# A change to a kernel

A Trainium2 kernel in raw Bass. Each change is traced through the code before it is run; then its result is given, and at the end why.

## The inputs

From the reference program:

~~~python
kernel_name = 'mk_cond_seq_d4_seqx_r4_4664d1'
~~~

The reference program's inputs, by name, type and shape:

~~~text
x: float32 [16, 256, 256]
condB_dt: float32 [16]
itok_B_0_15: int32 [16]
condB_t: float32 [16]
itok_B_34_63: int32 [16]
fside_Bx16xSxS_0: float32 [16, 16, 256, 256]
mask_Bx1xSxS_bk0: bool [16, 1, 256, 256]
L0_cond_A_grid: float32 [2, 256, 256]
L0_cond_B_grid: float32 [3, 256, 256]
L1_cond_down_W: float32 [64, 256]
L1_cond_down_b: float32 [64]
L1_cond_up_W: float32 [256, 64]
L1_cond_up_b: float32 [256]
L1_cond_expert_W: float32 [16, 64, 64]
L1_cond_expert_b: float32 [16, 64]
L1_cond_domain_emb: float32 [16, 64]
L1_cond_ln_gamma: float32 [256]
L1_cond_ln_beta: float32 [256]
L2_cond_W1: float32 [128, 512]
L2_cond_b1: float32 [512]
L2_cond_W2: float32 [512, 512]
L2_cond_b2: float32 [512]
L2_cond_Wsc: float32 [512, 256]
L2_cond_bsc: float32 [256]
L2_cond_Wsh: float32 [512, 256]
L2_cond_bsh: float32 [256]
L2_cond_gamma: float32 [256, 256]
L2_cond_beta: float32 [256, 256]
L2_cond_W_in: float32 [256, 256]
L2_cond_b_in: float32 [256]
L2_cond_W_out: float32 [256, 256]
L2_cond_b_out: float32 [256]
L3_cond_W_ada: float32 [256, 512]
L3_cond_b_ada: float32 [512]
L3_cond_Wq: float32 [256, 256]
L3_cond_bq: float32 [256]
L3_cond_Wk: float32 [256, 256]
L3_cond_bk: float32 [256]
L3_cond_Wv: float32 [256, 256]
L3_cond_bv: float32 [256]
L3_cond_Wo: float32 [256, 256]
L3_cond_bo: float32 [256]
L3_cond_W1: float32 [256, 1024]
L3_cond_b1: float32 [1024]
L3_cond_W2: float32 [1024, 256]
L3_cond_b2: float32 [256]
L3_cond_g2: float32 [256]
L3_cond_beta2: float32 [256]
~~~

## The kernel

This version passes the check below. Parts that the changes do not touch are left out, as marked.

~~~python
from contextlib import ExitStack
import numpy as np
import concourse.bass as bass
from concourse import mybir
ALU = mybir.AluOpType
ACT = mybir.ActivationFunctionType
AXX = mybir.AxisListType.X
F32 = mybir.dt.float32
BF16 = mybir.dt.bfloat16
I32 = mybir.dt.int32
U8 = mybir.dt.uint8
P = 128
B, S, D = 16, 256, 256
PAIRS = B // 2
H, DH = 16, 16
A, E = 64, 16
EROW = 32
FF = 1024
FB = FF // P
C4 = 512
NC = 8
EPS = 1e-5
NEG = -1.0e30
BIG = 3.0e38
PAIR_W = 3 * DH
BATCH = 4
TILE = 32
CH = 2
NCH = 2 * H // CH
RING = 4
HALO = 32
LEAD = 1
HEADS = 2 * H
Q_PART = [2, 1, 0, 1, 0, 0]
K_PART = [0, 1, 2, 0, 1, 0]
Q_PLACE = [2 - part for part in Q_PART]
STACK_RUNS = [(0, 3), (3, 2), (5, 1)]
STACK = len(Q_PART) * DH
MAGIC = 12582912.0
# ... lines 40 to 43 left out
LAG_T, LAG_V = 2, 3
SLOTS = HEADS
TICKS = 4
HEAD_AT = {"scores": 0, "turn_p": 0, "times_v": 0.25, "finish_ctx": 0, "bias_and_max": 0, "copy_pt": 0, "exps": 0,
           "masks": 0}
AT = {"x4": (27.75, 46.25), "ctx_spread": (19.5, 40.5), "ctx": (19.75, 36.25), "ctx_scale": (19.5, 36.25),
# ... lines 50 to 64 left out
AT_FIRST = {"s_gelu": (3.25, 3.25), "s_sin": (0.25, 0.25), "s_se": (2.75, 2.75), "s_trig": (3.5, 3.5), "s_onehot": (4, 4),
# ... lines 66 to 69 left out
            "x1": (5.75, 12), "relu": (4.25, 7), "x1_turn": (4.75, 16.5), "x1T": (5, 7.25), "res1": (5.75, 13.75),
            "down": (6.25, 16.75), "hid": (5.75, 7.5), "expert": (6.5, 17.5), "expT": (6.5, 7.75), "up": (8.5, 18),
            "xs": (6.75, 15.5), "inv0": (10.25, 16), "x2": (7.25, 15.75), "stat0": (8, 22), "avg0": (9.25, 25),
            "var0": (10.25, 24), "inv1": (10.75, 31.5), "x2_turn": (12, 25), "aff0": (11.75, 24.5),
            "x2b": (13.5, 34.5), "y0": (6.75, 30.5), "w_in": (16, 28.75), "z": (13.25, 27.5), "avg1": (17, 29.5),
            "var1": (14.75, 30), "inv2": (15.75, 35.75), "aff1": (15, 32), "y1": (8, 32), "w_out": (20.5, 34.5),
            "x3": (18.5, 35), "inv3": (20.25, 43.5), "xn3": (20.5, 37.75), "x3_turn": (22.5, 38.25), "x4T": (22, 38),
            "q": (22.5, 40), "qf": (28, 39.75), "q_split": (22.25, 40.25), "q_out": (28, 40.75), "k": (22.5, 40.75),
            "kf": (28, 40.5), "k_split": (22.25, 41), "k_out": (29, 42.75), "v": (28.5, 43.25), "V": (25.75, 44)}
AT_LAST = {"ctx_spread": (23.25, 35.25), "ctx": (20.5, 41.25), "ctx_scale": (20.5, 38.5), "wo": (22, 46),
           "x5": (22, 48.5), "inv5": (33.75, 45), "hn": (23.75, 53), "hn_turn": (24.25, 50.5), "hT": (23.5, 40),
           "x5b": (37.25, 73), "w1": ((25.75, 26, 27.5, 29.25), (51.75, 54.75, 59.5, 71.5)),
           "h1": ((24.75, 25.5, 27.25, 29), (47.5, 47.75, 54.25, 54.75)),
           "ff": ((24.25, 26.5, 29.5, 30.5), (54.5, 54.5, 58.25, 65)),
           "w2": ((31.25, 37, 47, 48.25), (67, 73.25, 75.75, 77.5)), "out": (55.25, 70), "store": (57, 68.75)}
SP_AT = {"front": (0, 7), "stacks": (1, 2, 9, 11), "mask": 6, "rows": (12, 3)}
END = 2 * SLOTS
STEPS = FB // 2
GROUP = 8
GROUPS = HEADS // GROUP
BATCHES = HEADS // BATCH
ORDER = [0, 2, 4, 6, 1, 3, 5, 7]
PR = 2
SIG = 1.702
WARM = {"begin": 50, "s_h2": 6, ("down", 0): 2, ("expert", 0): 2, ("up", 0): 2, ("avg0", 0): 4, ("w_in", 0): 10,
        ("w_out", 0): 6, ("x3_turn", 0): 14, ("q", 0): 3}
def wait_alone(eng, sem, value):
    eng.wait_ge(sem, value)
    eng.nop(nofuse=True)
def window(ap, offset, dims):
    first = list(ap.ap[0])
    return bass.AP(ap.tensor, ap.offset + offset, [first] + [list(d) for d in dims])
def adapter_to_attention_kernel(nc, i, out):
    with ExitStack() as keep:
        def sb(name, shape, dt=F32):
            return keep.enter_context(nc.sbuf_tensor(name, shape, dt))
        def sem(name):
            return keep.enter_context(nc.semaphore(name))
        ident = sb("ident", [P, P])
# ... lines 109 to 124 left out
        wq, wk, wv, wo = (sb(n, [P, 2, D]) for n in ("wq", "wk", "wv", "wo"))
# ... lines 126 to 136 left out
        rows_dram = nc.dram_tensor("rows_dram", [B, 2 * D], F32, kind="Internal").ap()
        eb = sb("eb", [P, B])
        dt_row = sb("dt_row", [P, B])
        sel_dram = nc.dram_tensor("sel_dram", [B, A, A], F32, kind="Internal").ap()
        part_dram = nc.dram_tensor("part_dram", [2, 2, 3, D, S], BF16, kind="Internal").ap()
# ... lines 142 to 158 left out
        F = sb("F", [P, 4, D])
        bufs = sb("front", [P, 2, 9, 2, D])
        p_a0, p_b0, p_b1, p_b2, p_u, p_w, X1, X3, x1 = ([bufs[:, b, n] for b in range(2)] for n in range(9))
# ... lines 162 to 184 left out
        V = sb("V", [P, 4, H // 2, PAIR_W])
# ... lines 186 to 190 left out
        PT = sb("PT", [P, BATCH, 2, S])
        rsum = sb("rsum", [P, GROUPS, 2, GROUP])
        rinv = sb("rinv", [P, GROUPS, 2, GROUP])
        tanh = sb("tanh", [P, 2 * S])
        ctxU = sb("ctxU", [P, 2, 2 * S])
        ctxT = sb("ctxT", [P, 2, 2 * S])
        spread = tanh
        rows = tanh[0:B, :]
        h2_raw = tanh[:, 0:P]
        cond_raw = tanh[:, P:3 * P]
        x5 = sb("x5", [P, 4, D])
        x5b = x5
        end_ffT = qs[:, 0:H * S].bitcast(F32).rearrange("p (f n) -> p f n", f=FB)
        etab = qs[0:EROW + 1, :].bitcast(F32)
        sel = ks[:, 0:4 * 512].bitcast(F32)
        cW1 = PT[:, 0, :, :].rearrange("p c s -> p (c s)")
        gA1, halfA = (PT[:, n, :, :] for n in (1, 2))
        cW2 = ffT[:, :, :].rearrange("p (c x) s -> p c (x s)", x=2)
        cWsc = x5
        cWsh = ctxU[:, :, :].rearrange("p c (x s) -> p (c x) s", x=2)
        cWada = ctxT
        stats = sb("stats", [P, 4, 6])
# ... lines 213 to 223 left out
        G, SP_, TP = (keep.enter_context(nc.psum_tensor(n, [P, 2, 512], F32))
                      for n in ("G", "scores_ps", "PT_ps"))
        CP, FP = (keep.enter_context(nc.psum_tensor(n, [P, 512], F32)) for n in ("ctx_ps", "ff_ps"))
        Gt = G[:, :, :].rearrange("p c (t n) -> p (c t) n", t=2)
        GF = [G[:, b, :].rearrange("p (c s) -> p c s", c=2) for b in range(2)]
        Ft = FP[:, :].rearrange("p (t n) -> p t n", t=2)
        SB, TB = ([x[:, b, :].rearrange("p (t n) -> p t n", t=2) for b in range(2)] for x in (SP_, TP))
        END_W1 = [TB[0], TB[1], SB[1], GF[0]]
        END_W2 = [GF[1][:, 0, :], SB[0][:, 1, :]]
# ... lines 233 to 260 left out
        mstat_ok, mstat_mm, mstat_read, affine_ok, y_ok, var_ok, rstd_ok, stored = (
            [sem(f"{n}{b}") for b in range(2)]
            for n in ("mstat_ok", "mstat_mm", "mstat_read", "affine_ok", "y_ok", "var_ok", "rstd_ok", "stored"))
        back_var_ok, back_rstd_ok = sem("back_var_ok"), sem("back_rstd_ok")
        part_written = [[sem(f"{n}_written{b}") for b in range(2)] for n in "qk"]
        stack_loaded = [sem(f"stack_loaded{n}") for n in range(4)]
        mask_ok, identb_ok = sem("mask_ok"), sem("identb_ok")
        score_mm, biased, prob_ok, pt_tr, pt_ok, pv_mm, ctx_ok = (
            sem(n) for n in ("score_mm", "biased", "prob_ok", "pt_tr", "pt_ok", "pv_mm", "ctx_ok"))
        ctx_tr, spread_ok, ctxT_ok, wo_mm, x5_ok, hn_ok, hn_tr, hT_ok = (
            sem(n) for n in ("ctx_tr", "spread_ok", "ctxT_ok", "wo_mm", "x5_ok", "hn_ok", "hn_tr", "hT_ok"))
        x5b_ok, w1_mm, tanh_ok, ff_ok, w2_mm, out_ok = (
            sem(n) for n in ("x5b_ok", "w1_mm", "tanh_ok", "ff_ok", "w2_mm", "out_ok"))
        done = {n: sem(f"{n}_links") for n in ("front", "back")}
        x_in = i["x"].rearrange("(i b) (c p) y -> i p (b c) y", b=2, p=P)
        x_out = out.rearrange("(i b) (c p) y -> i p (b c) y", b=2, p=P)
        mask_in = i["mask_Bx1xSxS_bk0"].rearrange("(i b) o (c p) k -> i p (b o c) k", b=2, p=P)
        side_in = i["fside_Bx16xSxS_0"].rearrange("(i b) h (c p) k -> i p (b h c) k", b=2, p=P)
        sel_in = sel_dram.rearrange("b a o -> a b o")
        sel_out = sel_dram.rearrange("b a o -> b (a o)").rearrange("b (k t x) -> t b k x", k=2, t=4)
        part_out = part_dram.rearrange("w b j (c p) n -> w b p j c n", p=P)
        part_in = part_dram.rearrange("w b j (d h) n -> w b (j d) h n", h=H)
        def mat(name):
            return i[name].rearrange("(c p) n -> p c n", p=P)
        def grid(name, m):
            return i[name][m].rearrange("(c p) y -> p c y", p=P)
        def bc(ap, n):
            return window(ap, 0, [[0, n], list(ap.ap[1])])
        block = keep.enter_context(nc.Block())
        def ends(j, b):
            return j == PAIRS - 1 and b == 1
        def bank(step, j, b, m=0):
            if not ends(j, b):
                return Ft
            return END_W1[m] if step == "w1" else {"ctx": GF[0], "wo": GF[1], "hn": SB[0]}[step]
        def k_bank(j, b):
            return Ft if j == 0 and b == 0 else GF[b]
        def ff_at(j, b):
            return end_ffT if ends(j, b) else ffT
        def tanh_at(j, b, m):
            if not ends(j, b):
                return tanh[:, :]
            return bias[:, m % RING, 0:2, :].rearrange("p q k -> p (q k)")
        def ticks(count):
            return [n / TICKS for n in range(count * TICKS)]
        def run(eng, heads, front, back):
            def head(j, n, with_back):
                for name, part in heads.items():
                    if n % 1 == HEAD_AT[name]:
                        part(j, int(n), with_back)
            def turn(j, first=False, second=False, last=False):
                for n in ticks(SLOTS):
                    head(j, n, not first)
                    if not first and not second:
                        back(j - 2, n + 2 * SLOTS)
                    if not first:
                        back(j - 1, n + SLOTS)
                    back(j, n)
                    front(j, n + SLOTS)
                    if not last:
                        front(j + 1, n)
            for n in ticks(SLOTS):
                front(0, n)
            turn(0, first=True)
            turn(1, second=True)
            for j in range(2, PAIRS - 1):
                turn(j)
            turn(PAIRS - 1, last=True)
            for n in ticks(END):
                head(PAIRS - 1, n + HEADS, True)
                back(PAIRS - 2, n + 2 * SLOTS)
                back(PAIRS - 1, n + SLOTS)
        def slot(step, j, b):
            return (AT_FIRST if j == 0 and step in AT_FIRST else AT_LAST if j == PAIRS - 1 and step in AT_LAST else AT)[step][b]
        def seqs(step, j, n):
            return [b for b in range(2) if slot(step, j, b) == n]
        def once(step, j, n):
            return j == 0 and AT_FIRST[step][0] == n
        def pieces(step, j, n):
            return [(b, m) for b in range(2) for m in range(len(slot(step, j, b))) if slot(step, j, b)[m] == n]
        def later(j):
            return j > 0
        def head_at(n):
            b, slot = divmod(n, H)
            return b, slot // GROUP * GROUP + ORDER[slot % GROUP]
        def lagged(j, n, lag, with_back):
            if n >= lag:
                return (j, n - lag) if n - lag < HEADS else None
            return (j - 1, n - lag + HEADS) if with_back else None
        class Links:
            def __init__(self, eng, name):
                self.eng, self.name, self.n = eng, name, 0
            def __call__(self, ins, alone=False):
                self.n += 1
                ins.then_inc(done[self.name], 1)
                if alone:
                    wait_alone(self.eng, done[self.name], self.n)
                else:
                    self.eng.wait_ge(done[self.name], self.n)
        @block.sync
        def _(sp):
            def load_front(j, b):
                sp.dma_start(F[:, 2 * b:2 * b + 2, :], x_in[j, :, 2 * b:2 * b + 2, :]).then_inc(f_loaded[b], 16)
            def load_rows(j, b):
                seq = 2 * j + b
                sp.dma_start(ada[:, :], rows_dram[seq:seq + 1, :].partition_broadcast(P)).then_inc(ada_loaded[b], 16)
            def load_mask(j):
                sp.dma_start(mask_raw[:, :, :], mask_in[j]).then_inc(mask_loaded, 16)
            def load_stacks(j, b, g):
                mine = slice(g * GROUP, (g + 1) * GROUP)
                for w, order in enumerate((Q_PLACE, K_PART)):
                    if g == 0:
                        wait_alone(sp, part_written[w][b], (j + 1) * 16)
                    for s, count in STACK_RUNS:
                        src = part_in[w, b, order[s] * DH:(order[s] + count) * DH, mine]
                        sp.dma_start(stacks[w][s * DH:(s + count) * DH, b, mine, :], src
                                     ).then_inc(stack_loaded[2 * b + g], 16)
            def turn(j, first, last):
                for c in range(NCH):
                    for b in range(2):
                        if c == SP_AT["front"][b] and not last:
                            wait_alone(sp, x1_pre, LEAD + 2 * j + b + 1)
                            load_front(j + 1, b)
                        for g in range(2):
                            if c == SP_AT["stacks"][2 * b + g]:
                                if not first:
                                    wait_alone(sp, score_mm, (j - 1) * HEADS + b * H + (g + 1) * GROUP)
                                load_stacks(j, b, g)
                    if c == SP_AT["rows"][1]:
# ... lines 390 to 455 left out
        def _(pool):
            def next_mask(j, b):
                pool.wait_ge(mask_loaded, (j + 1) * 16)
                if later(j):
                    pool.wait_ge(score_mm, (j - 1) * HEADS + (b + 1) * H)
                pool.nop(nofuse=True)
                half = slice(2 * b, 2 * b + 2)
                nc.gpsimd.tensor_scalar(mask_add[:, half, :], mask_raw[:, half, :], NEG, None, ALU.mult).then_inc(mask_ok, 1)
            def inv_std(v, r, v_ok, r_ok, count):
                pool.wait_ge(v_ok, count)
                nc.gpsimd.tensor_tensor(r, v, half_neg[:, 0:r.shape[1]], ALU.pow).then_inc(r_ok, 1)
            def front(j, n):
                def inv(b, m, k):
                    inv_std(var[:, b, 0:m], rstd[:, b, 0:m], var_ok[b], rstd_ok[b], 4 * j + k + 1)
                for b in seqs("prods_p", j, n):
                    pool.wait_ge(f_loaded[b], (j + 1) * 16)
                    if later(j):
                        pool.wait_ge(part_written[0][b], j * 16)
                        pool.wait_ge(part_written[1][b], j * 16)
                    else:
                        pool.wait_ge(gA0_in, 16)
                        pool.wait_ge(gB1_in, 16)
                    for dst, g in ((p_a0, gA0), (p_b1, gB1)):
                        nc.gpsimd.tensor_tensor(dst[b], F[:, 2 * b:2 * b + 2, :], g[:, :, :],
                                                ALU.mult).then_inc(prods, 1)
                if once("s_fill", j, n):
                    nc.gpsimd.memset(V[:, :, :, :], 0.0).then_inc(ones_set, 1)
                    nc.gpsimd.tensor_copy(identb[:, :], ident[:, :]).then_inc(identb_ok, 1)
                if once("s_mask", j, n):
                    next_mask(0, 0)
                    next_mask(0, 1)
                for b in seqs("res1", j, n):
                    if not later(j):
                        pool.wait_ge(adapter_loaded, 6 * 16)
                    pool.wait_ge(x1_ok, 2 * j + b + 1)
                    nc.gpsimd.tensor_tensor(res1[b], x1[b], bc(up_b[:, :], 2), ALU.add).then_inc(res1_ok, 1)
                for b in seqs("inv0", j, n):
                    inv(b, 2, 0)
                for b in seqs("inv1", j, n):
                    inv(b, 1, 1)
                for b in seqs("x2b", j, n):
                    if not later(j):
                        pool.wait_ge(film_loaded, 4 * 16)
                    pool.wait_ge(x2_ok, 2 * j + b + 1)
                    nc.gpsimd.tensor_tensor(x2b[b], x2[b], bc(b_out[:, :], 2), ALU.add).then_inc(x2b_ok, 1)
                for b in seqs("inv2", j, n):
                    inv(b, 1, 2)
                for b in seqs("inv3", j, n):
                    inv(b, 2, 3)
                for b in seqs("x4", j, n):
                    half = x4[:, 2 * b:2 * b + 2, :]
                    pool.wait_ge(ada_loaded[b], (j + 1) * 16)
                    pool.wait_ge(xn3_ok, 2 * j + b + 1)
                    if later(j):
                        pool.wait_ge(x5_ok, 2 * (j - 1) + b + 1)
                    nc.gpsimd.tensor_tensor(half, xn3[b], bc(ada[:, 0:D], 2), ALU.mult).then_inc(x4_ok, 1)
                    pool.wait_ge(x4_ok, 2 * (2 * j + b) + 1)
                    nc.gpsimd.tensor_tensor(half, half, bc(ada[:, D:2 * D], 2), ALU.add).then_inc(x4_ok, 1)
            def back(j, n):
                for b in seqs("ctx_spread", j, n):
                    pool.wait_ge(ctx_ok, LEAD + GROUPS * j + GROUPS // 2 * (b + 1))
                    if b or later(j):
                        pool.wait_ge(ff_ok, (2 * j + b) * STEPS)
                    pool.nop(nofuse=True)
                    nc.gpsimd.tensor_copy(spread[:, :], window(rinv[:, 2 * b, :, :], 0, [[1, 4 * GROUP], [0, DH]])
                                          ).then_inc(spread_ok, 1)
                for b in seqs("inv5", j, n):
                    inv_std(back_var[:, 2 * b:2 * b + 2, 0], back_rstd[:, 2 * b:2 * b + 2, 0], back_var_ok,
                            back_rstd_ok, 2 * j + b + 1)
                for b in seqs("x5b", j, n):
                    if not later(j):
                        pool.wait_ge(back_loaded, 7 * 16)
                    pool.wait_ge(hn_ok, 2 * j + b + 1)
                    half = slice(2 * b, 2 * b + 2)
                    nc.gpsimd.tensor_tensor(x5b[:, half, :], x5[:, half, :], bc(b2[:, :], 2), ALU.add).then_inc(x5b_ok, 1)
            def masks(j, n, with_back):
                last = j == PAIRS - 1
                if n == AT["mask"][0] and not last and n < SLOTS:
                    next_mask(j + 1, 0)
                if n == AT["mask"][1] and with_back:
                    next_mask(j, 1)
            nc.gpsimd.memset(ident[:, :], 0.0).then_inc(idn, 1)
            pool.wait_ge(idn, 1)
            nc.gpsimd.affine_select(out=ident[:, :], in_=ident[:, :], compare_op=ALU.not_equal, fill=1.0,
                                    base=0, pattern=[[-1, P]], channel_multiplier=1).then_inc(const_set, 1)
            nc.gpsimd.memset(mean_mat[:, :], 1.0 / P).then_inc(const_set, 1)
            nc.gpsimd.memset(half_neg[:, :], -0.5).then_inc(const_set, 1)
            nc.gpsimd.memset(zero_eps[:, 0:1], 0.0).then_inc(const_set, 1)
            nc.gpsimd.memset(zero_eps[:, 1:2], EPS).then_inc(const_set, 1)
            pool.wait_ge(const_set, 5)
            run(pool, {"masks": masks}, front, back)
        @block.vector
        def _(dve):
            link, link_b = Links(dve, "front"), Links(dve, "back")
            def row_stats(link, src, st, m, v, v_ok):
                tiles = src.shape[1]
                for t in range(tiles):
                    ins = nc.vector.bn_stats(out=st[:, t, :], in_=src[:, t, :])
                link(ins, alone=True)
                for t in range(tiles):
                    ins = nc.vector.bn_aggr(out=m[:, t, :], in_=st[:, t, :])
                link(ins)
                nc.vector.tensor_scalar(v, m[:, :, 1], EPS, None, ALU.add).then_inc(v_ok, 1)
            def row_norm(dst, src, m, r):
                for t in range(src.shape[1]):
                    ins = nc.vector.tensor_scalar(dst[:, t, :], src[:, t, :], m[:, t, 0:1], r[:, t:t + 1],
                                                  ALU.subtract, ALU.mult)
                return ins
            def whole_stats(link, b, x):
                for c in range(2):
                    ins = nc.vector.bn_stats(out=stats[:, 2 * b + c, :], in_=x[:, c, :])
                link(ins, alone=True)
                link(nc.vector.bn_aggr(out=ms[:, b, :], in_=stats[:, 2 * b:2 * b + 2, :].rearrange("p c n -> p (c n)")))
                mean, square = ms[:, b, 0:1], ms[:, b, 1:2]
                nc.vector.scalar_tensor_tensor(out=square, in0=mean, scalar=mean, in1=square,
                                               op0=ALU.mult, op1=ALU.add).then_inc(mstat_ok[b], 1)
            def whole_var(link, b, count):
                dve.wait_ge(mstat_mm[b], count)
                nc.vector.tensor_tensor(gs[:, b, :], G[:, b, 0:2], zero_eps[:, :], ALU.add).then_inc(mstat_read[b], 1)
                dve.wait_ge(mstat_read[b], count)
                link(nc.vector.tensor_tensor(nmr[:, b:b + 1], gs[:, b, 0:1], gs[:, b, 0:1], ALU.mult))
                nc.vector.tensor_tensor(var[:, b, 0:1], gs[:, b, 1:2], nmr[:, b:b + 1], ALU.subtract).then_inc(var_ok[b], 1)
            def affine(link, dst, src, b):
                link(nc.vector.scalar_tensor_tensor(out=dst, in0=src, scalar=gs[:, b, 0:1], in1=gammaT[:, :, :],
                                                    op0=ALU.subtract, op1=ALU.mult))
                nc.vector.scalar_tensor_tensor(out=dst, in0=dst, scalar=rstd[:, b, 0:1], in1=betaT[:, :, :],
                                               op0=ALU.mult, op1=ALU.add).then_inc(affine_ok[b], 1)
            inner, left, right = slice(1, D - 1), slice(0, D - 2), slice(2, D)
            def front(j, n):
# ... lines 585 to 730 left out
                for b in seqs("xn3", j, n):
                    mine = slice(2 * b, 2 * b + 2)
                    dve.wait_ge(rstd_ok[b], 4 * j + 4)
                    row_norm(xn3[b], x3[b], mv[:, mine, :], rstd[:, b, :]).then_inc(xn3_ok, 1)
                for w in range(2):
                    for b in seqs(("q_split", "k_split")[w], j, n):
# ... lines 737 to 744 left out
                for b in seqs("V", j, n):
                    dve.wait_ge(qkv_mm[2], 2 * j + b + 1)
                    if later(j):
                        dve.wait_ge(pv_mm, LEAD + (j - 1) * BATCHES + (b + 1) * BATCHES // 2)
                    else:
                        dve.wait_ge(ones_set, 1)
                        dve.wait_ge(qkv_loaded, 7 * 16)
                    for t in range(2):
                        ins = nc.vector.tensor_tensor(
                            window(V[:, :, :, :], (2 * b + t) * (H // 2) * PAIR_W, [[PAIR_W, H // 2], [2 * DH, 2], [1, DH]]),
                            GF[b][:, t, :].rearrange("p (i e d) -> p i e d", e=2, d=DH),
                            bv[:, :].rearrange("p (i e d) -> p i e d", e=2, d=DH), ALU.add)
                    ins.then_inc(V_ok, 1)
            def back(j, n):
                for b in seqs("ctx_scale", j, n):
                    mine = slice(b * S, (b + 1) * S)
                    dve.wait_ge(ctx_tr, 2 * j + b + 1)
                    nc.vector.tensor_tensor(ctxT[:, :, mine], bank("ctx", j, b), ctxU[:, :, mine], ALU.mult).then_inc(ctxT_ok, 1)
                for b in seqs("x5", j, n):
                    half = slice(2 * b, 2 * b + 2)
                    dve.wait_ge(wo_mm, LEAD + 2 * j + b + 1)
                    dve.wait_ge(x4_ok, 2 * (2 * j + b + 1))
                    if later(j):
                        dve.wait_ge(stored[b], 16 * j)
                    nc.vector.tensor_tensor(x5[:, half, :], bank("wo", j, b), x4[:, half, :], ALU.add).then_inc(x5_ok, 1)
                    dve.wait_ge(x5_ok, 2 * j + b + 1)
                    row_stats(link_b, x5[:, half, :], back_stats[:, half, :], back_mv[:, half, :],
                              back_var[:, half, 0], back_var_ok)
                for b in seqs("hn", j, n):
                    half = slice(2 * b, 2 * b + 2)
                    dve.wait_ge(back_rstd_ok, 2 * j + b + 1)
                    row_norm(ff_at(j, b)[:, 0:2, :], x5[:, half, :], back_mv[:, half, :], back_rstd[:, half, 0]).then_inc(hn_ok, 1)
                for b, m in pieces("ff", j, n):
                    dve.wait_ge(tanh_ok, (2 * j + b) * STEPS + m + 1)
                    pair = ff_at(j, b)[:, 2 * m:2 * m + 2, :].rearrange("p f n -> p (f n)")
                    nc.vector.scalar_tensor_tensor(out=pair, in0=tanh_at(j, b, m), scalar=1.0, in1=pair,
                                                   op0=ALU.add, op1=ALU.mult).then_inc(ff_ok, 1)
                for b in seqs("out", j, n):
                    dve.wait_ge(w2_mm, 2 * j + b + 1)
                    dve.wait_ge(x5b_ok, 2 * j + b + 1)
                    half = x5b[:, 2 * b:2 * b + 2, :]
                    if not ends(j, b):
                        nc.vector.tensor_tensor(half, Ft, half, ALU.add).then_inc(out_ok, 1)
                        continue
                    for t in range(2):
                        ins = nc.vector.tensor_tensor(half[:, t, :], END_W2[t], half[:, t, :], ALU.add)
                    ins.then_inc(out_ok, 1)
            def bias_and_max(j, n, with_back):
                if n >= HEADS:
                    return
                c = n // CH
                dve.wait_ge(bias_loaded[c % RING], (j * (NCH // RING) + c // RING + 1) * 16 * CH)
                dve.wait_ge(score_mm, j * HEADS + n + 1)
                dve.nop(nofuse=True)
                for q in range(2):
                    t = bias[:, c % RING, 2 * (n % CH) + q, :]
                    nc.vector.tensor_tensor_reduce(
                        out=t, in0=SP_[:, n % 2, q * S:(q + 1) * S],
                        in1=t, scale=-1.0, scalar=BIG,
                        op0=ALU.add, op1=ALU.min, accum_out=nmax[:, n, q:q + 1]).then_inc(biased, 1)
            def finish_group(j, g):
                b, half = divmod(g, 2)
                dve.wait_ge(pv_mm, LEAD + j * BATCHES + 2 * (g + 1))
                if half == 0 and later(j):
                    dve.wait_ge(spread_ok, 2 * (j - 1) + b + 1)
                nc.vector.reciprocal(rinv[:, g, :, :], rsum[:, g, :, :])
                nc.vector.tensor_copy(ctxU[:, half, b * S:(b + 1) * S], CP[:, 0:S]).then_inc(ctx_ok, 1)
            def finish_ctx(j, n, with_back):
                if n % GROUP == LAG_V and (n > LAG_V or with_back) and n <= HEADS + LAG_V:
                    if n > LAG_V:
                        finish_group(j, n // GROUP - 1)
                    else:
                        finish_group(j - 1, GROUPS - 1)
# ... lines 818 to 827 left out
        def _(act):
            def evac(dst, src, done_sem, scale=1.0, b=0.0):
                ins = nc.scalar.activation(dst, src, ACT.Identity, bias=b, scale=scale)
                if done_sem is not None:
                    ins.then_inc(done_sem, 1)
            def front(j, n):
# ... lines 834 to 850 left out
                if once("s_bq", j, n):
                    act.wait_ge(qkv_loaded, 7 * 16)
                    nc.scalar.mul(bq[:, :], bq[:, :], DH ** -0.5).then_inc(scaled, 1)
                    act.wait_ge(scaled, 1)
                if once("s_h2", j, n):
# ... lines 856 to 878 left out
                for b in seqs("hid", j, n):
                    if not later(j):
                        act.wait_ge(adapter_loaded, 6 * 16)
                    act.wait_ge(down_mm, 2 * j + b + 1)
                    nc.scalar.activation(hidT[b], GF[b][:, 0, 0:P], ACT.Gelu, bias=down_b[:, 0:1]).then_inc(hid_ok, 1)
                for b in seqs("expT", j, n):
                    if not later(j):
# ... lines 886 to 915 left out
            def back(j, n):
                for b in seqs("hT", j, n):
                    act.wait_ge(hn_tr, 2 * j + b + 1)
                    for c in range(2):
                        evac(ctxT[:, c, b * S:(b + 1) * S], bank("hn", j, b)[:, c, :], hT_ok if c else None, scale=g2[:, c:c + 1],
                             b=beta2[:, c:c + 1])
                for b, m in pieces("h1", j, n):
                    act.wait_ge(w1_mm, (2 * j + b) * STEPS + m + 1)
                    if m > 0 and not ends(j, b):
                        act.wait_ge(ff_ok, (2 * j + b) * STEPS + m)
                    for e in range(2):
                        f = 2 * m + e
                        nc.scalar.activation(tanh_at(j, b, m)[:, e * S:(e + 1) * S], bank("w1", j, b, m)[:, e, :], ACT.Tanh,
                                             bias=b1s[:, f:f + 1], scale=SIG / 2)
                    for e in range(2):
                        f = 2 * m + e
                        ins = nc.scalar.activation(ff_at(j, b)[:, f, :], bank("w1", j, b, m)[:, e, :], ACT.Identity, bias=b1[:, f:f + 1])
                    ins.then_inc(tanh_ok, 1)
                for b in seqs("store", j, n):
                    act.wait_ge(out_ok, LEAD + 2 * j + b + 1)
                    act.dma_start(x_out[j, :, 2 * b:2 * b + 2, :], x5b[:, 2 * b:2 * b + 2, :]).then_inc(stored[b], 16)
            def exps(j, n, with_back):
                if n >= HEADS:
                    return
                g, h = n // GROUP, ORDER[n % GROUP]
                if with_back or n >= PR:
                    act.wait_ge(pt_tr, LEAD + j * HEADS + n - PR + 1)
                for q in range(2):
                    act.wait_ge(biased, LEAD + j * 2 * HEADS + 2 * n + q + 1)
                    ins = nc.scalar.activation(Pr[:, n % PR, q, :], bias[:, n // CH % RING, 2 * (n % CH) + q, :],
                                               ACT.Exp, bias=nmax[:, n, q:q + 1], scale=-1.0,
                                               accum_out=rsum[:, g, q, h:h + 1])
                ins.then_inc(prob_ok, 1)
            def copy_pt(j, n, with_back):
                which = lagged(j, n, LAG_T, with_back)
                if which is None:
                    return
                j, m = which
                act.wait_ge(pt_tr, LEAD + j * HEADS + m + 1)
                if m % BATCH == 0:
                    act.wait_ge(pv_mm, LEAD + j * BATCHES + m // BATCH)
                nc.scalar.activation(PT[:, m % BATCH, :, :].rearrange("p c q -> p (c q)"),
                                     TP[:, m % 2, :], ACT.Identity).then_inc(pt_ok, 1)
# ... lines 959 to 976 left out
            act.dma_start(downT[:, :, :], mat("downT")).then_inc(adapter_loaded, 16)
            act.wait_ge(up_zero, 2)
            for t in range(2):
                act.dma_start(upT[t * A:(t + 1) * A, t, :], i["upT"]).then_inc(adapter_loaded, 16)
                act.dma_start(down_b[t * A:(t + 1) * A, :], i["L1_cond_down_b"].rearrange("(a o) -> a o", o=1)
                              ).then_inc(adapter_loaded, 16)
            act.dma_start(up_b[:, :], i["L1_cond_up_b"].partition_broadcast(P)).then_inc(adapter_loaded, 16)
            run(act, {"copy_pt": copy_pt, "exps": exps}, front, back)
            for b in range(2):
                act.wait_ge(stored[b], 16 * PAIRS)
        @block.tensor
        def _(pe):
            def turned(dst, src):
                for t in range(2):
                    for c in range(2):
                        ins = pe.transpose(dst[:, c, t * P:(t + 1) * P], src[:, t, c * P:(c + 1) * P], ident[:, :])
                return ins
            def warm(where, bank=CP):
                for _ in range(WARM.get(where, 0)):
                    pe.matmul(bank[:, 0:P], mean_mat[:, :], mean_mat[:, :], start=True, stop=True)
            def by_feature(w, xT, dst):
                for m in range(2):
                    for c in range(2):
                        ins = pe.matmul(dst[:, m, :], w[:, c, m * P:(m + 1) * P], xT[:, c, :],
                                        start=(c == 0), stop=(c == 1))
                return ins
            def by_token(w, xT, b):
                for t in range(2):
                    for c in range(2):
                        ins = pe.matmul(GF[b][:, t, :], xT[:, c, t * P:(t + 1) * P], w[:, c, :],
                                        start=(c == 0), stop=(c == 1))
                return ins
            def front(j, n):
# ... lines 1010 to 1025 left out
                if once("s_h2t", j, n):
                    pe.wait_ge(const_set, 5)
                    pe.wait_ge(h2_raw_ok, 1)
                    pe.transpose(FP[:, P:2 * P], h2_raw, ident[:, :]).then_inc(h2_tr, 1)
                if once("s_sel", j, n):
                    pe.wait_ge(a_loaded, 4 * 16)
# ... lines 1032 to 1116 left out
                for k in range(2):
                    for b in seqs(("avg0", "avg1")[k], j, n):
                        if not later(j):
                            warm((("avg0", "avg1")[k], b))
                        pe.wait_ge(mstat_ok[b], 2 * j + k + 1)
                        pe.matmul(G[:, b, 0:2], mean_mat[:, :], ms[:, b, :], start=True, stop=True).then_inc(mstat_mm[b], 1)
                    if k == 0:
                        for b in seqs("x2_turn", j, n):
                            pe.wait_ge(mstat_read[b], 2 * j + 1)
                            turned(GF[b], x2[b]).then_inc(x2_tr, 1)
                        for b in seqs("w_in", j, n):
                            if not later(j):
                                warm(("w_in", b))
                            pe.wait_ge(y_ok[b], 2 * j + 1)
                            if not later(j):
                                pe.wait_ge(film_loaded, 4 * 16)
                            by_feature(w_in, yT[b], GF[b]).then_inc(win_mm, 1)
                for b in seqs("w_out", j, n):
                    if not later(j):
# ... lines 1136 to 1139 left out
                for b in seqs("x3_turn", j, n):
                    if not later(j):
                        warm(("x3_turn", b))
                    pe.wait_ge(xn3_ok, 2 * j + b + 1)
                    turned(GF[b], xn3[b]).then_inc(x3_tr, 1)
                for b in seqs("q", j, n):
                    if not later(j):
                        warm(("q", b))
                    pe.wait_ge(x4T_ok, LEAD + 2 * j + b + 1)
                    if not later(j):
                        pe.wait_ge(qkv_loaded, 7 * 16)
                    by_feature(wq, x4T[:, :, b * S:(b + 1) * S], GF[b]).then_inc(qkv_mm[0], 1)
                for b in seqs("k", j, n):
                    if not later(j):
# ... lines 1154 to 1160 left out
                    pe.wait_ge(qk_ok[0], 2 * j + b + 1)
                    if k_bank(j, b) is not Ft:
                        pe.wait_ge(qk_ok[1], 2 * j + b + 1)
                    by_token(wv, x4T[:, :, b * S:(b + 1) * S], b).then_inc(qkv_mm[2], 1)
            def back(j, n):
                for b in seqs("ctx", j, n):
                    if not ends(j, b):
                        pe.wait_ge(out_ok, LEAD + 2 * j + b)
                    pe.wait_ge(spread_ok, 2 * j + b + 1)
                    for t in range(2):
                        for c in range(2):
                            ins = pe.transpose(bank("ctx", j, b)[:, c, t * P:(t + 1) * P],
                                               spread[:, (2 * c + t) * P:(2 * c + t + 1) * P], ident[:, :])
                    ins.then_inc(ctx_tr, 1)
                for b in seqs("wo", j, n):
                    pe.wait_ge(ctxT_ok, 2 * j + b + 1)
                    if not later(j):
                        pe.wait_ge(back_loaded, 7 * 16)
                    for t in range(2 * b, 2 * b + 2):
                        for c in range(2):
                            ins = pe.matmul(bank("wo", j, b)[:, t % 2, :], ctxT[:, c, t * P:(t + 1) * P], wo[:, c, :],
                                            start=(c == 0), stop=(c == 1))
                    ins.then_inc(wo_mm, 1)
                for b in seqs("hn_turn", j, n):
                    pe.wait_ge(hn_ok, 2 * j + b + 1)
                    turned(bank("hn", j, b), ff_at(j, b)[:, 0:2, :]).then_inc(hn_tr, 1)
                for b, m in pieces("w1", j, n):
                    if m == 0:
                        pe.wait_ge(hT_ok, 2 * j + b + 1)
                    elif not ends(j, b):
                        pe.wait_ge(tanh_ok, (2 * j + b) * STEPS + m)
                    for e in range(2):
                        f = 2 * m + e
                        for c in range(2):
                            ins = pe.matmul(bank("w1", j, b, m)[:, e, :], w1[:, c, f * P:(f + 1) * P], ctxT[:, c, b * S:(b + 1) * S],
                                            start=(c == 0), stop=(c == 1))
                    ins.then_inc(w1_mm, 1)
                for b, piece in pieces("w2", j, n):
                    if ends(j, b):
                        pe.wait_ge(ff_ok, (2 * j + b) * STEPS + piece + 1)
                        for f in (2 * piece, 2 * piece + 1):
                            for t in range(2):
                                ins = pe.matmul(END_W2[t], end_ffT[:, f, t * P:(t + 1) * P], w2[:, f, :],
                                                start=(f == 0), stop=(f == FB - 1))
                        if piece == STEPS - 1:
                            ins.then_inc(w2_mm, 1)
                        continue
                    t, part = divmod(piece, 2)
                    if piece == 0:
                        pe.wait_ge(ff_ok, (2 * j + b + 1) * STEPS)
                        if not later(j):
                            pe.wait_ge(scaled, 3)
                    for f in range(part * FB // 2, (part + 1) * FB // 2):
                        ins = pe.matmul(Ft[:, t, :], ffT[:, f, t * P:(t + 1) * P], w2[:, f, :],
                                        start=(f == 0), stop=(f == FB - 1))
                    if piece == 3:
                        ins.then_inc(w2_mm, 1)
            def scores(j, h, with_back):
                if j == 0 and h == 0:
# ... lines 1220 to 1225 left out
                if h % GROUP == 0:
                    pe.wait_ge(stack_loaded[h // GROUP], (j + 1) * 16 * 2 * len(STACK_RUNS))
                b, hh = head_at(h)
                pe.wait_ge(biased, LEAD + j * 2 * HEADS + 2 * max(h - 1, 0))
                pe.matmul(SP_[:, h % 2, :], identb[:, :], mask_add[:, 2 * b:2 * b + 2, :].rearrange("p q k -> p (q k)"),
                          start=True, stop=False)
# ... lines 1232 to 1236 left out
            def turn_p(j, n, with_back):
                which = lagged(j, n, LAG_T, with_back)
                if which is None:
                    return
                j, m = which
                pe.wait_ge(prob_ok, LEAD + j * HEADS + m + 1)
                pe.wait_ge(pt_ok, LEAD + j * HEADS + max(m - 1, 0))
                for q in range(2):
                    for c in range(2):
                        ins = pe.transpose(TP[:, m % 2, c * S + q * P:c * S + (q + 1) * P],
                                           Pr[:, m % PR, q, c * P:(c + 1) * P], ident[:, :])
                ins.then_inc(pt_tr, 1)
            def times_v(j, n, with_back):
# ... lines 1250 to 1258 left out
                if not odd:
                    pe.wait_ge(ctx_ok, LEAD + j * GROUPS + 2 * b + half)
                if part == 0:
                    pe.wait_ge(V_ok, 2 * j + b + 1)
                pe.wait_ge(pt_ok, LEAD + j * HEADS + m + 1)
                for c in range(2):
                    for n in range(BATCH):
# ... lines 1266 to 1274 left out
_DIRECT = ['x', 'condB_dt', 'itok_B_0_15', 'condB_t', 'itok_B_34_63', 'fside_Bx16xSxS_0', 'mask_Bx1xSxS_bk0',
# ... lines 1276 to 1281 left out
_COLUMNS = ['L2_cond_b1', 'L2_cond_b2', 'L2_cond_bsc', 'L2_cond_bsh', 'L3_cond_b_ada', 'L2_cond_b_in', 'L3_cond_bq',
            'L3_cond_bk', 'L3_cond_g2', 'L3_cond_beta2', 'L3_cond_b1']
def _shape_constants():
# ... lines 1285 to 1291 left out
    def freqs(half):
        step = np.float32(-np.log(10000.0) / (half - 1))
        return np.exp(np.arange(half, dtype=np.float32) * step).astype(np.float32)
    cols[:, 0] = np.tile(freqs(P // 2), 2)
# ... lines 1296 to 1303 left out
def kernel(**inputs):
# ... lines 1305 to 1322 left out
    for name, a in data.items():
        arrays[f"in_{name}_dram"] = a
        aps[name] = nc.dram_tensor(f"in_{name}_dram", a.shape, _mybir.dt.from_np(a.dtype), kind="ExternalInput").ap()
    out = nc.dram_tensor("out_0_dram", (B, S, D), _mybir.dt.float32, kind="ExternalOutput").ap()
# ... lines 1327 to 1330 left out
~~~

## The check

Each version is built for the chip and then run in the instruction-level simulator with its race detector on. The run must end, and the outputs must be finite and agree with the reference within bounds. A version can fail by a data race, a semaphore race, a deadlock, NaN or inf, wrong values, a read of memory that it has not written, or a refusal by the build. The simulator fills memory that was never written with NaN and refuses most reads of bytes that still belong to an earlier tile. The race detector takes semaphore waits and drains, with what follows from them, as order. Queue order serves between TensorE's matmuls and transposes, except in the row-tile case below; on another engine it does not order a compute instruction's write after an earlier compute instruction's read, whatever the distance. It also counts as data races, when nothing orders them, two engines on one PSUM bank and 32-partition quadrant, reads included; two matmuls from different row tiles of one tiling mode into one bank and quadrant; and two Pool instructions in which different Q7 cores both read or both write the same 16 partitions, the cores being counted from each operand's start partition. A wait on an engine's compute instruction covers its earlier compute instructions. Most reads of SBUF or PSUM bytes last written under another tensor's name are refused, padding included.

## Change 1, to the kernel above

~~~diff
--- before.py
+++ after.py
@@ -76,13 +76,14 @@
             "x3": (18.5, 35), "inv3": (20.25, 43.5), "xn3": (20.5, 37.75), "x3_turn": (22.5, 38.25), "x4T": (22, 38),
             "q": (22.5, 40), "qf": (28, 39.75), "q_split": (22.25, 40.25), "q_out": (28, 40.75), "k": (22.5, 40.75),
             "kf": (28, 40.5), "k_split": (22.25, 41), "k_out": (29, 42.75), "v": (28.5, 43.25), "V": (25.75, 44)}
-AT_LAST = {"ctx_spread": (23.25, 35.25), "ctx": (20.5, 41.25), "ctx_scale": (20.5, 38.5), "wo": (22, 46),
+AT_LAST = {"ctx_spread": (23.25, 34.5), "ctx": (20.5, 30.75), "ctx_scale": (20.5, 30.75), "wo": (22, 33.75),
            "x5": (22, 48.5), "inv5": (33.75, 45), "hn": (23.75, 53), "hn_turn": (24.25, 50.5), "hT": (23.5, 40),
            "x5b": (37.25, 73), "w1": ((25.75, 26, 27.5, 29.25), (51.75, 54.75, 59.5, 71.5)),
            "h1": ((24.75, 25.5, 27.25, 29), (47.5, 47.75, 54.25, 54.75)),
            "ff": ((24.25, 26.5, 29.5, 30.5), (54.5, 54.5, 58.25, 65)),
            "w2": ((31.25, 37, 47, 48.25), (67, 73.25, 75.75, 77.5)), "out": (55.25, 70), "store": (57, 68.75)}
 SP_AT = {"front": (0, 7), "stacks": (1, 2, 9, 11), "mask": 6, "rows": (12, 3)}
+AT_END = {"rinv": 33, "spread": 36, "ctx": 33.5, "factor": 34, "wo": 35}
 END = 2 * SLOTS
 STEPS = FB // 2
 GROUP = 8
@@ -200,6 +201,8 @@
         cond_raw = tanh[:, P:3 * P]
         x5 = sb("x5", [P, 4, D])
         x5b = x5
+        end_spread = p_a0[1][:, :, :].rearrange("p c n -> p (c n)")
+        end_factor = p_b0[1][:, 0, :]
         end_ffT = qs[:, 0:H * S].bitcast(F32).rearrange("p (f n) -> p f n", f=FB)
         etab = qs[0:EROW + 1, :].bitcast(F32)
         sel = ks[:, 0:4 * 512].bitcast(F32)
@@ -271,6 +274,7 @@
             sem(n) for n in ("ctx_tr", "spread_ok", "ctxT_ok", "wo_mm", "x5_ok", "hn_ok", "hn_tr", "hT_ok"))
         x5b_ok, w1_mm, tanh_ok, ff_ok, w2_mm, out_ok = (
             sem(n) for n in ("x5b_ok", "w1_mm", "tanh_ok", "ff_ok", "w2_mm", "out_ok"))
+        end_rinv_ok, end_factor_ok = sem("end_rinv_ok"), sem("end_factor_ok")
         done = {n: sem(f"{n}_links") for n in ("front", "back")}
         x_in = i["x"].rearrange("(i b) (c p) y -> i p (b c) y", b=2, p=P)
         x_out = out.rearrange("(i b) (c p) y -> i p (b c) y", b=2, p=P)
@@ -338,6 +342,8 @@
             return j == 0 and AT_FIRST[step][0] == n
         def pieces(step, j, n):
             return [(b, m) for b in range(2) for m in range(len(slot(step, j, b))) if slot(step, j, b)[m] == n]
+        def at_end(step, j, n):
+            return j == PAIRS - 1 and AT_END[step] == n
         def later(j):
             return j > 0
         def head_at(n):
@@ -513,11 +519,21 @@
                     nc.gpsimd.tensor_tensor(half, half, bc(ada[:, D:2 * D], 2), ALU.add).then_inc(x4_ok, 1)
             def back(j, n):
                 for b in seqs("ctx_spread", j, n):
+                    if ends(j, b):
+                        pool.wait_ge(ctx_ok, LEAD + GROUPS * j + 3)
+                        pool.nop(nofuse=True)
+                        nc.gpsimd.tensor_copy(end_spread[:, 0:S], window(rinv[:, 2, :, :], 0, [[1, 2 * GROUP], [0, DH]])
+                                              ).then_inc(spread_ok, 1)
+                        continue
                     pool.wait_ge(ctx_ok, LEAD + GROUPS * j + GROUPS // 2 * (b + 1))
                     if b or later(j):
                         pool.wait_ge(ff_ok, (2 * j + b) * STEPS)
                     pool.nop(nofuse=True)
                     nc.gpsimd.tensor_copy(spread[:, :], window(rinv[:, 2 * b, :, :], 0, [[1, 4 * GROUP], [0, DH]])
+                                          ).then_inc(spread_ok, 1)
+                if at_end("spread", j, n):
+                    pool.wait_ge(end_rinv_ok, 1)
+                    nc.gpsimd.tensor_copy(end_spread[:, S:2 * S], window(rinv[:, 3, :, :], 0, [[1, 2 * GROUP], [0, DH]])
                                           ).then_inc(spread_ok, 1)
                 for b in seqs("inv5", j, n):
                     inv_std(back_var[:, 2 * b:2 * b + 2, 0], back_rstd[:, 2 * b:2 * b + 2, 0], back_var_ok,
@@ -759,7 +775,17 @@
                 for b in seqs("ctx_scale", j, n):
                     mine = slice(b * S, (b + 1) * S)
                     dve.wait_ge(ctx_tr, 2 * j + b + 1)
+                    if ends(j, b):
+                        nc.vector.tensor_tensor(ctxT[:, 0, mine], bank("ctx", j, b)[:, 0, :], ctxU[:, 0, mine], ALU.mult
+                                                ).then_inc(ctxT_ok, 1)
+                        continue
                     nc.vector.tensor_tensor(ctxT[:, :, mine], bank("ctx", j, b), ctxU[:, :, mine], ALU.mult).then_inc(ctxT_ok, 1)
+                if at_end("rinv", j, n):
+                    dve.wait_ge(prob_ok, LEAD + PAIRS * HEADS)
+                    nc.vector.reciprocal(rinv[:, 3, :, :], rsum[:, 3, :, :]).then_inc(end_rinv_ok, 1)
+                if at_end("factor", j, n):
+                    dve.wait_ge(ctx_tr, 2 * PAIRS + 1)
+                    nc.vector.tensor_copy(end_factor, GF[0][:, 1, :]).then_inc(end_factor_ok, 1)
                 for b in seqs("x5", j, n):
                     half = slice(2 * b, 2 * b + 2)
                     dve.wait_ge(wo_mm, LEAD + 2 * j + b + 1)
@@ -786,9 +812,9 @@
                     if not ends(j, b):
                         nc.vector.tensor_tensor(half, Ft, half, ALU.add).then_inc(out_ok, 1)
                         continue
-                    for t in range(2):
-                        ins = nc.vector.tensor_tensor(half[:, t, :], END_W2[t], half[:, t, :], ALU.add)
-                    ins.then_inc(out_ok, 1)
+                    nc.vector.tensor_tensor(half[:, 0, :], END_W2[0], half[:, 0, :], ALU.add).then_inc(out_ok, 1)
+                    dve.wait_ge(w2_mm, 2 * PAIRS + 1)
+                    nc.vector.tensor_tensor(half[:, 1, :], END_W2[1], half[:, 1, :], ALU.add).then_inc(out_ok, 1)
             def bias_and_max(j, n, with_back):
                 if n >= HEADS:
                     return
@@ -805,6 +831,10 @@
             def finish_group(j, g):
                 b, half = divmod(g, 2)
                 dve.wait_ge(pv_mm, LEAD + j * BATCHES + 2 * (g + 1))
+                if j == PAIRS - 1 and g == GROUPS - 1:
+                    dve.wait_ge(end_factor_ok, 1)
+                    nc.vector.tensor_tensor(ctxT[:, 1, S:2 * S], CP[:, 0:S], end_factor, ALU.mult).then_inc(ctxT_ok, 1)
+                    return
                 if half == 0 and later(j):
                     dve.wait_ge(spread_ok, 2 * (j - 1) + b + 1)
                 nc.vector.reciprocal(rinv[:, g, :, :], rsum[:, g, :, :])
@@ -933,6 +963,11 @@
                     ins.then_inc(tanh_ok, 1)
                 for b in seqs("store", j, n):
                     act.wait_ge(out_ok, LEAD + 2 * j + b + 1)
+                    if ends(j, b):
+                        act.dma_start(x_out[j, :, 2:3, :], x5b[:, 2:3, :]).then_inc(stored[b], 16)
+                        act.wait_ge(out_ok, LEAD + 2 * PAIRS + 1)
+                        act.dma_start(x_out[j, :, 3:4, :], x5b[:, 3:4, :]).then_inc(stored[b], 16)
+                        continue
                     act.dma_start(x_out[j, :, 2 * b:2 * b + 2, :], x5b[:, 2 * b:2 * b + 2, :]).then_inc(stored[b], 16)
             def exps(j, n, with_back):
                 if n >= HEADS:
@@ -983,7 +1018,7 @@
             act.dma_start(up_b[:, :], i["L1_cond_up_b"].partition_broadcast(P)).then_inc(adapter_loaded, 16)
             run(act, {"copy_pt": copy_pt, "exps": exps}, front, back)
             for b in range(2):
-                act.wait_ge(stored[b], 16 * PAIRS)
+                act.wait_ge(stored[b], 16 * (PAIRS + b))
         @block.tensor
         def _(pe):
             def turned(dst, src):
@@ -1167,13 +1202,35 @@
                     if not ends(j, b):
                         pe.wait_ge(out_ok, LEAD + 2 * j + b)
                     pe.wait_ge(spread_ok, 2 * j + b + 1)
+                    if ends(j, b):
+                        for t in range(2):
+                            ins = pe.transpose(GF[0][:, 0, t * P:(t + 1) * P], end_spread[:, t * P:(t + 1) * P], ident[:, :])
+                        ins.then_inc(ctx_tr, 1)
+                        continue
                     for t in range(2):
                         for c in range(2):
                             ins = pe.transpose(bank("ctx", j, b)[:, c, t * P:(t + 1) * P],
                                                spread[:, (2 * c + t) * P:(2 * c + t + 1) * P], ident[:, :])
                     ins.then_inc(ctx_tr, 1)
+                if at_end("ctx", j, n):
+                    pe.wait_ge(ctxT_ok, 2 * PAIRS)
+                    pe.wait_ge(spread_ok, 2 * PAIRS + 1)
+                    for t in range(2):
+                        ins = pe.transpose(GF[0][:, 1, t * P:(t + 1) * P], end_spread[:, S + t * P:S + (t + 1) * P], ident[:, :])
+                    ins.then_inc(ctx_tr, 1)
+                if at_end("wo", j, n):
+                    pe.wait_ge(ctxT_ok, 2 * PAIRS + 1)
+                    for t in range(2):
+                        ins = pe.matmul(GF[1][:, t, :], ctxT[:, 1, S + t * P:S + (t + 1) * P], wo[:, 1, :],
+                                        start=False, stop=(t == 1))
+                    ins.then_inc(wo_mm, 1)
                 for b in seqs("wo", j, n):
                     pe.wait_ge(ctxT_ok, 2 * j + b + 1)
+                    if ends(j, b):
+                        for t in range(2):
+                            pe.matmul(GF[1][:, t, :], ctxT[:, 0, S + t * P:S + (t + 1) * P], wo[:, 0, :],
+                                      start=(t == 0), stop=False)
+                        continue
                     if not later(j):
                         pe.wait_ge(back_loaded, 7 * 16)
                     for t in range(2 * b, 2 * b + 2):
@@ -1198,12 +1255,12 @@
                 for b, piece in pieces("w2", j, n):
                     if ends(j, b):
                         pe.wait_ge(ff_ok, (2 * j + b) * STEPS + piece + 1)
-                        for f in (2 * piece, 2 * piece + 1):
-                            for t in range(2):
+                        for t in range(2):
+                            for f in (2 * piece, 2 * piece + 1):
                                 ins = pe.matmul(END_W2[t], end_ffT[:, f, t * P:(t + 1) * P], w2[:, f, :],
                                                 start=(f == 0), stop=(f == FB - 1))
-                        if piece == STEPS - 1:
-                            ins.then_inc(w2_mm, 1)
+                            if piece == STEPS - 1:
+                                ins.then_inc(w2_mm, 1)
                         continue
                     t, part = divmod(piece, 2)
                     if piece == 0:
~~~

### Trace

1. Hunks in order.
- AT_LAST: ctx_spread, ctx, ctx_scale and wo of the last sequence move to 34.5, 30.75, 30.75, 33.75. AT_END is new: rinv 33, ctx 33.5, factor 34, wo 35, spread 36.
- `end_spread` (`p_a0[1]`, 512 fp32) and `end_factor` (`p_b0[1][:, 0, :]`, 256 fp32) alias the `front` tensor. Semaphores `end_rinv_ok`, `end_factor_ok` and helper `at_end` are added.
- Pool: the spread for (7,1) splits into two halves.
- DVE: ctx_scale for (7,1) covers chunk 0 only. Early reciprocal of group 3, factor copy out of GF[0], `finish_group(7,3)` multiplies CP straight into ctxT. `out` gives two increments.
- ACT: the last store is split, and the final wait on `stored[1]` becomes 144.
- PE: ctx and wo split by chunk; last w2 loops t outside f, with two `w2_mm` increments.

2. Is each new tick reached once? The last turn calls `back(7, n)` for 0 to 31.75, and the final loop `back(7, n + SLOTS)` for 32 to 95.75. All ticks are quarters, so each runs once. Heads precede back at a tick.

3. Does tick 30.75 deadlock? DVE ctx_scale waits `ctx_tr` 16, from PE ctx at 30.75, which waits `spread_ok` 16, from Pool at 34.5, which waits `ctx_ok` LEAD+31. That increment is `finish_group(7,2)` at DVE n=27, ahead of 30.75. Pool work before 34.5 includes inv5(7,0) at 33.75, needing x5(7,0) on DVE at 22. Could pair 6 on Pool need late DVE work? PE ctx(7,0) at 20.5 waits `out_ok` LEAD+14, and DVE ctx_scale(7,0) at 20.5 depends on it, so DVE has put out(6,1) ahead of that. No cycle.

4. The second chain. DVE 33 waits `prob_ok` LEAD+256: `turn_p` for m=31 waits exactly that value, and exps gives one increment per head. Head 31's exps at ACT n=31 needs `pt_tr` for m=29, PE n=31, before PE blocks at 33.5. DVE 33 gives `end_rinv_ok`; Pool 36 gives `spread_ok` 17; PE 33.5 gives `ctx_tr` 17; DVE 34 gives `end_factor_ok`. On PE, the w2(7,0) piece at 31.25 waits `ff_ok` 60, whose last DVE piece is at 30.5, before 30.75.

5. `finish_group(7,3)` at n=35 needs `pv_mm` LEAD+64, and PE at 35 waits `ctxT_ok` 17 from it. The last times_v must therefore precede PE 35. With HEAD_AT 0.25 and LAG_V 3, head 31 falls at 34.25. Its opening lines are left out, but finish_ctx at n%8==3 fits that lag. It needs copy_pt at ACT n=33, which needs turn_p m=31 at PE 33, before 33.5. The chain ends.

6. Does the missing last `ctx_ok` starve a wait? The largest printed waits are times_v's LEAD+28+2+1 = LEAD+31 and Pool's new LEAD+31. Groups 0 to 2 of pair 7 supply 31.

7. Who last used `p_a0[1]` and `p_b0[1]`? Front work of (7,1), some of it unseen, with part DMAs apparently reading `front` bytes, since Pool waits `part_written` before rewriting them. Pool's write waits `ctx_ok` LEAD+31. That follows group 2's `pv_mm`, hence PE scores for b=1, hence `stack_loaded`, issued by SP after `wait_alone(sp, part_written[w][b], (j + 1) * 16)` for both w. DVE's earlier reads are covered by that DVE increment. DVE's own write of end_factor waits `ctx_tr` 17, which goes DVE, Pool, PE and back. The bytes stay under the name `front`.

8. rinv. DVE overwrites `rinv[:, 3]` at 33; Pool's earlier reader is spread(6,1), `spread_ok` 14. `finish_group(7,2)` already waited `2 * (j - 1) + b + 1` = 14. Pool reads group 2 after `ctx_ok`, group 3 after `end_rinv_ok`. Each window is 16 x 16 = 256 elements. Old column block 2c+t becomes S*c + t*P: the same map.

9. GF[0], one bank. PE writes chunk 0 after `spread_ok` 16, which follows DVE's V(7,0) read. DVE reads it and gives `ctxT_ok` 16; PE writes chunk 1 only after `pe.wait_ge(ctxT_ok, 2 * PAIRS)`. DVE copies chunk 1 and `end_factor_ok` orders finish_group, then `ctxT_ok` 17 reaches PE before any w1 reuse of GF[0]. Bank conflicts are excluded.

10. wo accumulation in GF[1], one bank. The first matmul, t=0, has start=True and clears the bank's bits; t=1 with start=False overwrites clear columns. At 35 both halves, start=False, add chunk 1. The Trainium skill's PSUM page names this idiom: first flag only on the first matmul in the bank, disjoint columns. Does anything else write that bank between 33.75 and 35? times_v is read out of CP, w2(7,0) uses FP, and turns use TP. V(7,1)'s read precedes `pv_mm` of its heads. The stop flag has no effect on data; one stop closes the bank at t=1.

11. Operands. finish_group multiplies PSUM CP by SBUF end_factor: one PSUM input. ctxU chunk 0 was written at n=27 and is ordered through `ctx_ok`, Pool, PE. ctxT chunk 1 gets CP times group 3's factor, as before. hT's later ACT write follows `wo_mm`, x5 and hn, so PE has read it. `wo_mm` still totals LEAD+16.

12. Dropped Pool wait on `ff_ok` 60: it guarded tanh, which (7,1) no longer writes with spread. Nothing printed else leans on it.

13. Tail. Swapping t and f keeps each bank's f=0 start. `w2_mm` becomes 16, then 17; DVE reads GF[1] while PE writes SB[0], another bank. `out_ok` becomes LEAD+16, LEAD+17. Rows 2 and 3 are disjoint between DMA read and DVE write. `stored[1]` reaches 7*16 + 32 = 144 = 16*(8+1); waiting for the full sum admits no partial meeting. DVE's earlier wait at 112 precedes both DMAs.

14. No fault was found. The riskiest access is Pool's write into `p_a0[1]`, closed by `pool.wait_ge(ctx_ok, LEAD + GROUPS * j + 3)` with SP's part_written waits behind it. Remaining doubt sits in unseen aliases of `front` and in times_v. The version should pass.

Verdict before the run: it passes the check (chance of passing: 85 in 100).

### Result

The version passed the check. It also gave the right result on a Trainium2 chip.

## Why change 1 passed

A near version deadlocked:

~~~text
DeadlockException: Deadlock detected!
simulate(): machine quiescent with 24 timeline(s) still parked — deadlock:
  core 0 I-13405: parked on SemWait { wait: SyncWait { sync_type: semaphore, id: 228, ant_name: Some("hn_ok"), wait_mode: sem_ge_imm, wait_value: Some(15), wait_reg: None }, receive_overhead_ns: 29 }
  core 0 I-13623: parked on SemWait { wait: SyncWait { sync_type: semaphore, id: 97, ant_name: Some("barrier_Pool_Activation_PE_DVE_SP_release"), wait_mode: sem_ge_imm, wait_value: Some(1), wait_reg: None }, receive_overhead_ns: 0 }
[cut]
~~~

From that version to this one:

~~~diff
--- before.py
+++ after.py
@@ -77,5 +77,5 @@
             "q": (22.5, 40), "qf": (28, 39.75), "q_split": (22.25, 40.25), "q_out": (28, 40.75), "k": (22.5, 40.75),
             "kf": (28, 40.5), "k_split": (22.25, 41), "k_out": (29, 42.75), "v": (28.5, 43.25), "V": (25.75, 44)}
-AT_LAST = {"ctx_spread": (23.25, 28.5), "ctx": (20.5, 30.75), "ctx_scale": (20.5, 30.75), "wo": (22, 33.75),
+AT_LAST = {"ctx_spread": (23.25, 34.5), "ctx": (20.5, 30.75), "ctx_scale": (20.5, 30.75), "wo": (22, 33.75),
            "x5": (22, 48.5), "inv5": (33.75, 45), "hn": (23.75, 53), "hn_turn": (24.25, 50.5), "hT": (23.5, 40),
            "x5b": (37.25, 73), "w1": ((25.75, 26, 27.5, 29.25), (51.75, 54.75, 59.5, 71.5)),
@@ -84,5 +84,5 @@
            "w2": ((31.25, 37, 47, 48.25), (67, 73.25, 75.75, 77.5)), "out": (55.25, 70), "store": (57, 68.75)}
 SP_AT = {"front": (0, 7), "stacks": (1, 2, 9, 11), "mask": 6, "rows": (12, 3)}
-AT_END = {"rinv": 33, "spread": 34, "ctx": 33.5, "factor": 34, "wo": 35}
+AT_END = {"rinv": 33, "spread": 36, "ctx": 33.5, "factor": 34, "wo": 35}
 END = 2 * SLOTS
 STEPS = FB // 2
~~~

The easiest place to break was Pool's queue order around `ctx_spread` of (7,1). It waits `ctx_ok` LEAD+31, which DVE gives in `finish_group(7,2)` at n=27. DVE reaches 27 only past hn(7,0) at 23.75, which waits `back_rstd_ok` 15. Pool's inv5(7,0) at 33.75 supplies that count.

With the spread at 34.5, inv5 is ahead of it in Pool's queue and the chain ends. The near version put it at 28.5. Pool then waited for DVE's 27, DVE sat at 23.75 waiting for Pool's 33.75, and inv5 stood behind the spread: a cycle. The message fits: I-13405 is parked on `hn_ok` 15, likely PE's hn_turn(7,0) at 24.25, since Pool's x5b(7,0) at 37.25 is unreachable.

The second half then had to follow. Left at 34, it would wait `end_rinv_ok` from DVE 33, while DVE at 30.75 needs `ctx_tr` 16, PE needs `spread_ok` 16, and that spread lies behind at 34.5. That mix is not run; 36 avoids it. The rule comes from the code: each engine issues its ticks in order, so a wait blocks everything queued behind it.

The trace in hindsight. The forecast was right. Step 3 came nearest: it followed `ctx_ok` LEAD+31 to DVE n=27 and noted that inv5(7,0) at 33.75 precedes 34.5. It did not trace hn(7,0) at 23.75, which waits `back_rstd_ok` 15 from that inv5 and stands ahead of 27. That is the dependence the near version broke, so its "No cycle" was true with the deciding link unstated. Step 4 likewise gives the chain through 36 without saying why 36 must follow 34.5.

Step 5 rested on left-out opening lines of times_v, and step 7 on unseen front code ("apparently reading"). The pass settles, for the checker, the doubts about aliases of `front` and times_v.

To carry over. When a wait is moved to an earlier tick on one engine, list what now queues behind it there, and check that the engine giving the awaited increment does not itself need one of those entries first, as DVE's hn needed Pool's inv5.
